# A change to a kernel

A Trainium2 kernel in raw Bass. Each change is traced through the code before it is run; then its result is given, and at the end why.

## The inputs

The reference program's inputs, by name, type and shape:

~~~text
x: float32 [32, 128, 128]
ctx_1024: float32 [32, 128, 128]
mask_Bx1xSxS2_if1: int32 [32, 1, 128, 128]
mask_BxS2_ik0: int32 [32, 128]
mask_BxS2xS_ik0: int32 [32, 128, 128]
L0_attn_WQ: float32 [128, 128]
L0_attn_WK: float32 [128, 128]
L0_attn_WV: float32 [128, 128]
L0_attn_WO: float32 [128, 128]
L0_xattn_w_q: float32 [128, 128]
L0_xattn_b_q: float32 [128]
L0_xattn_w_k: float32 [128, 128]
L0_xattn_b_k: float32 [128]
L0_xattn_w_v: float32 [128, 128]
L0_xattn_b_v: float32 [128]
L0_xattn_w_o: float32 [128, 128]
L0_xattn_b_o: float32 [128]
L0_ffn_Wg: float32 [128, 8]
L0_ffn_W1: float32 [8, 128, 256]
L0_ffn_W2: float32 [8, 256, 128]
L1_attn_slope_rate: float32 [8, 1, 1]
L1_attn_qkvu_w: float32 [512, 128]
L1_attn_qkvu_b: float32 [512]
L1_attn_out_w: float32 [128, 128]
L1_attn_out_b: float32 [128]
L1_attn_theta: float32 [8, 1, 16]
L1_ffn_expert_sel: float32 [64, 128]
L1_ffn_keys: float32 [64, 128, 128]
L1_ffn_values: float32 [64, 128, 128]
L2_attn_Wq: float32 [128, 128]
L2_attn_bq: float32 [128]
L2_attn_Wk: float32 [128, 128]
L2_attn_bk: float32 [128]
L2_attn_Wv: float32 [128, 128]
L2_attn_bv: float32 [128]
L2_attn_temperature: float32 [16, 1, 1]
L2_xattn_Wq: float32 [128, 128]
L2_xattn_bq: float32 [128]
L2_xattn_Wk: float32 [128, 128]
L2_xattn_bk: float32 [128]
L2_xattn_Wv: float32 [128, 128]
L2_xattn_bv: float32 [128]
L2_ffn_Wr: float32 [128, 8]
L2_ffn_Wi: float32 [8, 128, 128]
L2_ffn_Wo: float32 [8, 128, 128]
L3_attn_W_q: float32 [128, 128]
L3_attn_W_k: float32 [128, 128]
L3_attn_W_v: float32 [128, 128]
L3_attn_W_o: float32 [128, 128]
L3_attn_W_down_kv: float32 [128, 32]
L3_attn_W_up_k: float32 [32, 128]
L3_attn_W_up_v: float32 [32, 128]
L3_xattn_ln_w: float32 [128]
L3_xattn_ln_b: float32 [128]
L3_xattn_Wq: float32 [128, 512]
L3_xattn_Wkv: float32 [128, 1024]
L3_xattn_Wout: float32 [512, 128]
L3_ffn_w1: float32 [512, 128]
L3_ffn_b1: float32 [512]
L3_ffn_w2: float32 [128, 512]
L3_ffn_b2: float32 [128]
~~~

## The kernel

This version passes the check below. Parts that the changes do not touch are left out, as marked.

~~~python
import numpy as np
from contextlib import ExitStack
import concourse.bass as bass
import concourse.mybir as mybir
F32 = mybir.dt.float32
BF16 = mybir.dt.bfloat16
I32 = mybir.dt.int32
U32 = mybir.dt.uint32
ALU = mybir.AluOpType
ACT = mybir.ActivationFunctionType
AX = mybir.AxisListType.X
B, S, D = 32, 128, 128
G = 4
NG = B // G
GT = G * S
# ... lines 16 to 19 left out
ds = bass.ds
class Count:
    def __init__(self, sem):
        self.sem, self.base, self.per = sem, 0, 0
    def at(self, g, n):
        return self.sem, g * self.per + (self.base + n)
class Program:
# ... lines 27 to 33 left out
    def plan(self, **per):
        for name, n in per.items():
            self.count_of(name).per = n
        return [self.count_of(name) for name in per]
    def passed(self, passes):
        for s in self.counts.values():
            s.base += s.per * passes
            s.per = 0
def sb(p, ctx, name, shape, dt=F32):
    return ctx.enter_context(p.nc.sbuf_tensor(name, shape, dt))
class Chain:
    def __init__(self, eng, steps, g=0):
        self.eng, self.steps, self.g, self.n = eng, steps, g, 0
    def __call__(self, instruction):
        self.n += 1
        instruction.then_inc(self.steps.sem, 1)
        self.eng.wait_ge(*self.steps.at(self.g, self.n))
    def ends(self):
        assert self.n == self.steps.per, (self.steps.sem, self.n, self.steps.per)
def load_all(p):
    nc, ctx, ins = p.nc, p.ctx, p.inputs
    p.x = sb(p, ctx, "x_res", [128, B * D])
# ... lines 56 to 61 left out
    p.bank = [ctx.enter_context(nc.psum_tensor(f"bank{i}", [128, GT], F32)) for i in range(8)]
    p.w = {}
    def weight(name, shape, src=None):
        p.w[name] = sb(p, ctx, "w_" + name, shape)
        return p.w[name], ins[src or name]
# ... lines 67 to 74 left out
    rows = {"L0_xattn_b_v": 128, "L0_xattn_b_o": 128, "L1_attn_out_b": 128, "L2_attn_bk": 128,
            "L2_attn_bv": 128, "L2_xattn_bv": 128, "L3_ffn_b1": 512, "L3_ffn_b2": 128}
    for n, width in rows.items():
# ... lines 78 to 104 left out
    x_in, w_in, ones_m = (p.count_of(n) for n in ("x_in", "weights_in", "constant_steps"))
    with nc.Block(no_gpsimd_drain=True) as block:
        @block.sync
        def _(sp):
            for i in range(4):
                sp.dma_start(p.x[:, i * 1024:(i + 1) * 1024], ins["x"][:, i * 1024:(i + 1) * 1024]).then_inc(x_in.sem, 16)
            for t, src in loads:
                sp.dma_start(t[:], src).then_inc(w_in.sem, 16)
            sp.wait_ge(w_in.sem, 16 * len(loads))
        @block.gpsimd
        def _(pool):
# ... lines 116 to 120 left out
            for j in range(QUADS):
                rows = p.head_mask[32 * j:32 * j + 32, :]
                then(nc.gpsimd.affine_select(out=rows, in_=rows, compare_op=ALU.is_ge, fill=0.0, base=0,
                                             pattern=[[-HD, PER]], channel_multiplier=1))
                then(nc.gpsimd.affine_select(out=rows, in_=rows, compare_op=ALU.is_ge, fill=0.0, base=HD - 1,
                                             pattern=[[HD, PER]], channel_multiplier=-1))
        @block.vector
        def _(dve):
# ... lines 129 to 131 left out
            for b in range(B):
                nc.vector.bn_stats(p.stats[:, b, :], p.x[:, b * D:(b + 1) * D])
def norm_rows(p, name, again=None):
# ... lines 135 to 137 left out
    with ExitStack() as ctx:
        a, b, var, y, h, mean, root, veps = (
            sb(p, ctx, f"{name}_norm_{k}", [128, B]) for k in ("a", "b", "var", "y", "h", "mean", "root", "veps"))
        with nc.Block(no_gpsimd_drain=True) as block:
# ... lines 142 to 147 left out
            def _(dve):
# ... lines 149 to 162 left out
                then(v.tensor_scalar(b[:], b[:], 1.0 / D, None, ALU.mult))
# ... lines 164 to 178 left out
def rows_of_x(p, g, b, n=1):
    return p.x[:, ds(g * (G * D) + b * D, n * D)]
def normalise(p, dve, g, xn, xn_ready):
    for b in range(G):
        one = ds(g * G + b, 1)
        p.nc.vector.tensor_scalar(xn[:, b * D:(b + 1) * D], rows_of_x(p, g, b), p.rstd[:, one], p.shift[:, one],
                                  ALU.mult, ALU.add).then_inc(xn_ready.sem, 1)
def transpose_xn(p, pe, g, xn, xn_ready, bank, xnT_psum):
    for b in range(G):
        pe.wait_ge(*xn_ready.at(g, b + 1))
        last = p.nc.tensor.transpose(bank[:, b * S:(b + 1) * S], xn[:, b * D:(b + 1) * D], p.ident[:])
    last.then_inc(xnT_psum.sem, 1)
def row_statistics(p, dve, g, x_done):
    dve.wait_ge(*x_done.at(g, 1))
    for b in range(G):
        p.nc.vector.bn_stats(p.stats[:, ds(g * G + b, 1), :].rearrange("p a s -> p (a s)"), rows_of_x(p, g, b))
def batch(b):
    return slice(b * S, (b + 1) * S)
UNITS = 4 * G
def all_groups(eng, units):
    units(0, 0, UNITS, True, False)
    with eng.Fori(0, NG // 2 - 1) as i:
# ... lines 201 to 206 left out
def attention16(p, name, w_q, w_k, w_v, w_o=None, cross=False, b_q=None, b_k=None, b_v=None, b_o=None,
                scale=1.0, causal=False, where_mask=False, key_mask=False, decay=False):
    nc, ins = p.nc, p.inputs
    norm_rows(p, name)
    U = UNITS
    (xn_ready, xnT_psum, xnT_ready, q_psum, k_psum, v_psum, q_ready, k_ready, kmask_ready, v_ready, s_psum, max_ready,
     p_ready, t_psum, pt_ready, av_psum, r_ready, rT_psum, rT_ready, oT_ready, y_psum, x_done) = p.plan(
        xn_ready=G, xnT_psum=1, xnT_ready=1, q_psum=1, k_psum=1, v_psum=1, q_ready=1, k_ready=1, kmask_ready=U,
        v_ready=1, s_psum=U, max_ready=U, p_ready=U, t_psum=U, pt_ready=U, av_psum=G, r_ready=G,
        rT_psum=1, rT_ready=1, oT_ready=1, y_psum=1, x_done=1)
    ctx_in, mask_in, mask_ready, prep_ready = p.plan(ctx_in=16 * cross, mask_in=16 * (key_mask + 2 * where_mask),
                                                     mask_ready=(key_mask or 2 * where_mask), stage_prepared=0)
    raw_max, decayed, floor_steps, e_in, e_ready, z_psum, z_ready, ze_ready, sum_ready = p.plan(
# ... lines 220 to 222 left out
    r_steps, bias_added = p.plan(reciprocal_steps=G, bias_added=bool(b_o))
    w = p.w
    S_BANK, T_BANK, M_BANK, O_BANK = p.bank[0:4], p.bank[4:6], p.bank[6], p.bank[7]
    masked = causal or where_mask or key_mask
    with ExitStack() as ctx:
# ... lines 228 to 242 left out
        if where_mask:
# ... lines 244 to 246 left out
            z, ze = t("masked_v", [128, 2, GT]), t("masked_v_scaled", [128, G, D])
# ... lines 248 to 280 left out
        with nc.Block(no_gpsimd_drain=True) as block:
            if cross:
                @block.sync
                def _(sp):
                    def load(g):
                        sp.dma_start(ctxT[:], ins["ctx_T"][:, ds(g * GT, GT)]).then_inc(ctx_in.sem, 16)
                        if key_mask:
                            sp.dma_start(mask_q[:], ins["key_mask"].rearrange("(a b) k -> a b k", a=1)[:, ds(g * G, G), :]
                                         .to_broadcast([128, G, S])).then_inc(mask_in.sem, 16)
                        if where_mask:
                            sp.dma_start(mask_q[:].rearrange("p b k -> p (b k)"), ins["mask_qk"][:, ds(g * GT, GT)]).then_inc(mask_in.sem, 16)
                            sp.dma_start(mask_k[:], ins["mask_kq"][:, ds(g * GT, GT)]).then_inc(mask_in.sem, 16)
                    load(0)
                    with sp.Fori(1, NG) as g:
                        sp.wait_ge(*s_psum.at(g - 1, 1))
                        load(g)
# ... lines 297 to 324 left out
            def _(pe):
# ... lines 326 to 348 left out
                def values(g, a, b, first):
# ... lines 350 to 393 left out
                def outputs(g):
# ... lines 395 to 400 left out
                    last.then_inc(y_psum.sem, 1)
                def units(g, a, steps, first, last):
# ... lines 403 to 405 left out
                    for u in range(steps or AFTER):
# ... lines 407 to 412 left out
                        if u % 4 == 2 and not (first and u < 6) and not (not steps and u > 2):
                            h, ha, hu = before(g, a, u, 6)
                            values(h, ha, hu // 4, first)
# ... lines 416 to 468 left out
            def _(dve):
# ... lines 470 to 557 left out
                def add_output(g):
                    if b_o:
                        dve.wait_ge(*bias_added.at(g, 1))
                    dve.wait_ge(*y_psum.at(g, 1))
# ... lines 562 to 594 left out
class Router:
    def __init__(self, p, ctx, name, experts, kept, sigmoid=False, renormalise=False):
# ... lines 597 to 603 left out
        self.steps, self.logits_psum, self.logits_ready, self.scores_ready = p.plan(
# ... lines 605 to 618 left out
    def vector(self, dve, g, bank, gates, gates_ready):
# ... lines 620 to 651 left out
        for i in range(k):
            out = gates if i == 0 else self.part
            then(v.tensor_tensor(out[:], number, wide(self.where_f[:, :, i], n), ALU.is_equal))
            if i == 0:
                then(v.tensor_tensor(gates[:], gates[:], wide(self.top[:, :, 0], n), ALU.mult))
            else:
                then(v.tensor_tensor(self.part[:], self.part[:], wide(self.top[:, :, i], n), ALU.mult))
                last = v.tensor_tensor(gates[:], gates[:], self.part[:], ALU.add)
                if i < k - 1:
                    then(last)
        last.then_inc(gates_ready.sem, 1)
        then.ends()
def ffn_squared_relu(p, name):
    nc, ins, w = p.nc, p.inputs, p.w
    E, HALVES = 8, 2
    norm_rows(p, name)
    (xn_ready, xnT_psum, xnT_ready, h_psum, relu_ready, h_ready, y_psum, added, gates_ready, x_done) = p.plan(
        xn_ready=G, xnT_psum=1, xnT_ready=1, h_psum=E * HALVES, relu_ready=E * HALVES, h_ready=E * HALVES,
        y_psum=E, expert_added=E, gates_ready=1, x_done=1)
    w_in, prep = p.plan(expert_weights_in=0, stage_prepared=0)
    H_BANK, Y_BANK, L_BANK, M_BANK = p.bank[0:4], p.bank[4:6], p.bank[7], p.bank[6]
    with ExitStack() as ctx:
        t = lambda k, shape, dt=F32: sb(p, ctx, f"{name}_{k}", shape, dt)
        xn, xnT = front(p, name, ctx)
        w1, w2 = t("w1", [128, E, HALVES * 128]), t("w2", [128, E, HALVES, D])
        relu, h = t("relu", [128, 2, GT]), t("h", [128, 4, GT])
        gates = t("gates", [128, G, E])
        router = Router(p, ctx, name, E, 2, renormalise=True)
        with nc.Block(no_gpsimd_drain=True) as block:
            @block.sync
            def _(sp):
                sp.dma_start(w1[:], ins["L0_ffn_W1"]).then_inc(w_in.sem, 16)
                sp.dma_start(w2[:], ins["L0_ffn_W2"]).then_inc(w_in.sem, 16)
            @block.gpsimd
            def _(pool):
                Chain(pool, prep)(router.prepare(pool, prep))
                pool.wait_ge(*w_in.at(0, 32))
        prep.base += 1
        w_in.base += 32
        with nc.Block(no_gpsimd_drain=True) as block:
            @block.tensor
            def _(pe):
                mm = nc.tensor.matmul
                def up(g, e, a):
                    n = 2 * e + a
                    if n >= 4:
                        pe.wait_ge(*relu_ready.at(g, n - 3))
                    mm(H_BANK[n % 4][:], lhsT=w1[:, e, 128 * a:128 * a + 128], rhs=xnT[:], start=True, stop=True)\
                        .then_inc(h_psum.sem, 1)
                def down(g, e):
                    pe.wait_ge(*h_ready.at(g, 2 * e + 2))
                    if e >= 2:
                        pe.wait_ge(*added.at(g, e - 1))
                    for b in range(G):
                        for a in range(HALVES):
                            last = mm(Y_BANK[e % 2][:, batch(b)], lhsT=h[:, (2 * e + a) % 4, batch(b)], rhs=w2[:, e, a, :],
                                      start=(a == 0), stop=(a == 1))
                    last.then_inc(y_psum.sem, 1)
                with pe.Fori(0, NG) as g:
# ... lines 711 to 713 left out
                    for e in range(E):
                        up(g, e, 0)
                        up(g, e, 1)
                        if e:
                            down(g, e - 1)
                    down(g, E - 1)
            @block.scalar
            def _(act):
                nc.scalar.preload_act_table(ACT.Exp)
                with act.Fori(0, NG) as g:
# ... lines 724 to 726 left out
                    for n in range(E * HALVES):
                        act.wait_ge(*h_psum.at(g, n + 1))
                        if n >= 2:
                            act.wait_ge(*h_ready.at(g, n - 1))
                        nc.scalar.activation(relu[:, n % 2, :], H_BANK[n % 4][:], ACT.Relu).then_inc(relu_ready.sem, 1)
            @block.vector
            def _(dve):
                v = nc.vector
                def add_expert(g, e):
                    dve.wait_ge(*y_psum.at(g, e + 1))
                    if e:
                        dve.wait_ge(*added.at(g, e))
                    for b in range(G):
                        last = v.scalar_tensor_tensor(rows_of_x(p, g, b), Y_BANK[e % 2][:, batch(b)], gates[:, b, e:e + 1],
                                                      rows_of_x(p, g, b), ALU.mult, ALU.add)
                    last.then_inc(added.sem, 1)
                    if e == E - 1:
                        dve.wait_ge(*added.at(g, E))
                        v.tensor_copy(gates[:, 0, 0:1], gates[:, 0, 0:1]).then_inc(x_done.sem, 1)
                with dve.Fori(0, NG) as g:
                    normalise(p, dve, g, xn, xn_ready)
                    router.vector(dve, g, L_BANK, gates, gates_ready)
                    dve.wait_ge(*gates_ready.at(g, 1))
                    for n in range(E * HALVES):
                        dve.wait_ge(*relu_ready.at(g, n + 1))
                        if n >= 4:
                            dve.wait_ge(*y_psum.at(g, n // 2 - 1))
# ... lines 754 to 756 left out
                    add_expert(g, E - 1)
                    row_statistics(p, dve, g, x_done)
        p.passed(NG)
def ffn_linear_experts(p, name):
    nc, ins, w = p.nc, p.inputs, p.w
    E = 8
    norm_rows(p, name)
    xn_ready, xnT_psum, xnT_ready, y_psum, added, gates_ready, x_done = p.plan(
        xn_ready=G, xnT_psum=1, xnT_ready=1, y_psum=2 * G, expert_added=2 * G * 4, gates_ready=1, x_done=1)
    w_in, prep, product, copied = p.plan(expert_weights_in=0, stage_prepared=0, product_psum=0, product_ready=0)
    Y_BANK, L_BANK, M_BANK = p.bank[0:4], p.bank[7], p.bank[6]
    ORDER = [(0, 0), (1, 0), (0, 1), (1, 1), (2, 0), (3, 0), (2, 1), (3, 1)]
    with ExitStack() as ctx:
        t = lambda k, shape, dt=F32: sb(p, ctx, f"{name}_{k}", shape, dt)
        xn, xnT = front(p, name, ctx)
        wi, wo, wio = t("wiT", [128, E, 128]), t("wo", [128, E, D]), t("wio", [128, E, D])
        gates = t("gates", [128, G, E])
        router = Router(p, ctx, name, E, 2)
        with nc.Block(no_gpsimd_drain=True) as block:
            @block.sync
            def _(sp):
                sp.dma_start(wi[:], ins["L2_ffn_WiT"]).then_inc(w_in.sem, 16)
                sp.dma_start(wo[:], ins["L2_ffn_Wo"]).then_inc(w_in.sem, 16)
# ... lines 780 to 783 left out
            def _(pe):
                pe.wait_ge(*w_in.at(0, 32))
                for e in range(E):
# ... lines 787 to 794 left out
        w_in.base += 32
        product.base += 1
        with nc.Block(no_gpsimd_drain=True) as block:
            @block.tensor
            def _(pe):
                with pe.Fori(0, NG) as g:
# ... lines 801 to 803 left out
                    for n in range(2 * G):
                        b, i = ORDER[n]
                        if n >= 4:
                            pe.wait_ge(*added.at(g, 8 * ((n - 4) // 2) + 8))
                        nc.tensor.matmul(Y_BANK[(2 * b + i) % 4][:], lhsT=xnT[:, batch(b)],
                                         rhs=wio[:, 4 * i:4 * i + 4, :].rearrange("p e d -> p (e d)"),
                                         start=True, stop=True).then_inc(y_psum.sem, 1)
            @block.scalar
            def _(act):
                nc.scalar.preload_act_table(ACT.Exp)
                with act.Fori(0, NG) as g:
                    act.wait_ge(*xnT_psum.at(g, 1))
                    nc.scalar.activation(xnT[:], M_BANK[:], ACT.Copy).then_inc(xnT_ready.sem, 1)
                    router.scalar(act, g)
            @block.vector
            def _(dve):
                v = nc.vector
                with dve.Fori(0, NG) as g:
                    normalise(p, dve, g, xn, xn_ready)
                    router.vector(dve, g, L_BANK, gates, gates_ready)
                    dve.wait_ge(*gates_ready.at(g, 1))
                    n = 0
                    for n0 in (0, 4):
                        for i in range(2):
                            for e in range(4):
                                for b in (n0 // 2, n0 // 2 + 1):
                                    y = 2 * b + i
                                    if e == 0:
                                        dve.wait_ge(*y_psum.at(g, ORDER.index((b, i)) + 1))
                                    if n >= 2:
                                        dve.wait_ge(*added.at(g, n - 1))
                                    v.scalar_tensor_tensor(rows_of_x(p, g, b), Y_BANK[y % 4][:, batch(e)],
                                                           gates[:, b, 4 * i + e:4 * i + e + 1], rows_of_x(p, g, b),
                                                           ALU.mult, ALU.add).then_inc(added.sem, 1)
                                    n += 1
                    dve.wait_ge(*added.at(g, n))
                    v.tensor_copy(gates[:, 0, 0:1], gates[:, 0, 0:1]).then_inc(x_done.sem, 1)
                    row_statistics(p, dve, g, x_done)
        p.passed(NG)
def ffn_sigmoid_experts(p, name):
    nc, ins, w = p.nc, p.inputs, p.w
    E = 64
    norm_rows(p, name)
    xn_ready, xnT_psum, xnT_ready, gates_ready = p.plan(xn_ready=G, xnT_psum=1, xnT_ready=1, gates_ready=1)
    prep, = p.plan(stage_prepared=0)
    H_BANK, Y_BANK, L_BANK, M_BANK = p.bank[0:4], p.bank[4:8], p.bank[7], p.bank[6]
    with ExitStack() as ctx:
        t = lambda k, shape, dt=F32: sb(p, ctx, f"{name}_{k}", shape, dt)
        xn, xnT_now = front(p, name, ctx)
        gates_now = t("gates_now", [128, G, E])
        xnT, gates = t("xnT_all", [128, B * S]), t("gates", [128, B, E])
        keys, values = t("keys", [128, 2, 128]), t("values", [128, 2, D])
        relu = t("relu", [128, 4, GT])
        gate_now = t("gate_pair", [128, 2, B])
        router = Router(p, ctx, name, E, 4, sigmoid=True)
        with nc.Block(no_gpsimd_drain=True) as block:
            @block.gpsimd
            def _(pool):
                Chain(pool, prep)(router.prepare(pool, prep))
        prep.base += 1
        with nc.Block(no_gpsimd_drain=True) as block:
            @block.tensor
            def _(pe):
                with pe.Fori(0, NG) as g:
                    transpose_xn(p, pe, g, xn, xn_ready, M_BANK, xnT_psum)
                    pe.wait_ge(*xnT_ready.at(g, 1))
                    router.tensor(pe, g, xnT_now, w["L1_ffn_sel"], L_BANK)
            @block.scalar
            def _(act):
                nc.scalar.preload_act_table(ACT.Sigmoid)
                with act.Fori(0, NG) as g:
                    act.wait_ge(*xnT_psum.at(g, 1))
                    nc.scalar.activation(xnT_now[:], M_BANK[:], ACT.Copy).then_inc(xnT_ready.sem, 1)
                    nc.scalar.activation(xnT[:, ds(g * GT, GT)], M_BANK[:], ACT.Copy)
                    router.scalar(act, g)
            @block.vector
            def _(dve):
                with dve.Fori(0, NG) as g:
                    normalise(p, dve, g, xn, xn_ready)
                    router.vector(dve, g, L_BANK, gates_now, gates_ready)
# ... lines 884 to 954 stand in the diff
    with p.nc.Block(no_gpsimd_drain=True) as block:
        @block.vector
        def _(dve):
            for b in range(B):
                p.nc.vector.bn_stats(p.stats[:, b, :], p.x[:, b * D:(b + 1) * D])
def linear_attention(p, name):
    nc, ins, w = p.nc, p.inputs, p.w
    C1 = 6.28125
    C2 = float(np.round((2 * np.pi - C1) * 2 ** 20) / 2 ** 20)
    C3 = 2 * np.pi - C1 - C2
    ROUND = 1.5 * 2 ** 23
    norm_rows(p, name)
    (xn_ready, xnT_psum, xnT_ready, qk_psum, v_psum, u_psum, act_ready, turned, v_ready, u_ready, s_psum, e_ready, o_psum,
     uo_ready, sq_ready, ms_psum, y_psum, ms_in, root_ready, bias_added, tail, x_done) = p.plan(
        xn_ready=G, xnT_psum=1, xnT_ready=1, qk_psum=4, v_psum=1, u_psum=1, silu_ready=4, turned_ready=4, v_ready=G,
        u_ready=1, s_psum=16, masked_ready=16, av_psum=G, gated_ready=1, squares_ready=1, mean_square_psum=1, y_psum=1,
        variance_ready=1, root_ready=1, bias_added=1, tail_steps=1, x_done=1)
    prep, angle, sines = p.plan(stage_prepared=0, angle_steps=0, table_ready=0)
    M_BANK, Y_BANK, O_BANK = p.bank[6], p.bank[5], p.bank[7]
    V_BANK, U_BANK = p.bank[4], p.bank[5]
    with ExitStack() as ctx:
        t = lambda k, shape, dt=F32: sb(p, ctx, f"{name}_{k}", shape, dt)
        xn, xnT = front(p, name, ctx)
        silu, qk = t("silu", [128, 2, GT]), t("qk", [128, 4, GT])
        uT, uo, sq = t("uT", [128, GT]), t("uo", [128, GT]), t("sq", [128, GT])
        vpad = t("vpad", [128, G, 8 * 32])
        energy = t("energy", [128, 2, 8, S])
        keep = t("keep", [128, 8, S])
        table, pos, th, turns, whole = (t(k, [128, 2, S]) for k in ("table", "pos", "th", "turns", "whole"))
        quarter = t("quarter", [128, 1])
        ones = t("ones", [128, 1])
        veps, root, rs = t("veps", [128, G]), t("root", [128, G]), t("rs", [128, G])
        with nc.Block(no_gpsimd_drain=True) as block:
            @block.gpsimd
            def _(pool):
                then = Chain(pool, prep)
                then(nc.gpsimd.iota(pos[:], pattern=[[0, 2], [1, S]], base=0, channel_multiplier=0,
                                    allow_small_or_imprecise_dtypes=True))
                then(nc.gpsimd.memset(quarter[:], 1.0))
                for j in range(4):
                    rows = quarter[32 * j:32 * j + 32, :]
                    then(nc.gpsimd.affine_select(out=rows, in_=rows, compare_op=ALU.is_ge, fill=0.0, base=15,
                                                 pattern=[[0, 1]], channel_multiplier=-1))
                then(nc.gpsimd.memset(keep[:], 1.0))
                then(nc.gpsimd.affine_select(out=keep[:], in_=keep[:], compare_op=ALU.is_ge, fill=0.0, base=0,
                                             pattern=[[0, 8], [1, S]], channel_multiplier=-1))
                then(nc.gpsimd.memset(vpad[:], 0.0))
                then(nc.gpsimd.memset(ones[:], 1.0))
            @block.vector
            def _(dve):
                v = nc.vector
                then = Chain(dve, angle)
                dve.wait_ge(*prep.at(0, 8))
                for i in range(2):
                    then(v.tensor_scalar(th[:, i, :], pos[:, i, :], w["L1_attn_theta"][:, i:i + 1], None, ALU.mult))
                then(v.tensor_scalar(quarter[:], quarter[:], 0.25, None, ALU.mult))
                then(v.tensor_scalar(turns[:], th[:], 1 / (2 * np.pi), quarter[:], ALU.mult, ALU.add))
                then(v.tensor_scalar(whole[:], turns[:], ROUND, ROUND, ALU.add, ALU.subtract))
                for c in (C1, C2, C3):
                    then(v.scalar_tensor_tensor(th[:], whole[:], -c, th[:], ALU.mult, ALU.add))
                then(v.tensor_scalar(quarter[:], quarter[:], 2 * np.pi, None, ALU.mult))
                then(v.tensor_scalar(th[:], th[:], quarter[:], 3.1415925, ALU.add, ALU.min))
                then(v.tensor_scalar(th[:], th[:], -3.1415925, None, ALU.max))
                for h in range(8):
                    at = keep[:, 2 * (h % 4) + h // 4, :]
                    then(v.tensor_scalar(at, at, w["L1_attn_slope"][:, h:h + 1], None, ALU.mult))
            @block.scalar
            def _(act):
                act.wait_ge(*angle.at(0, 19))
                nc.scalar.activation(table[:], th[:], ACT.Sin)
                nc.scalar.activation(keep[:], keep[:], ACT.Exp)
        prep.base += 10
        angle.base += 19
        with nc.Block(no_gpsimd_drain=True) as block:
            @block.tensor
            def _(pe):
                mm = nc.tensor.matmul
                def scores(g, b, r):
                    u = 4 * b + r
                    if b > 0:
                        pe.wait_ge(*e_ready.at(g, u - 3))
                    rows = slice(32 * r, 32 * r + 32)
                    for i in range(2):
                        last = mm(p.bank[r][:, batch(i)], lhsT=qk[rows, 2 + i, batch(b)], rhs=qk[rows, i, batch(b)],
                                  start=True, stop=True)
                    last.then_inc(s_psum.sem, 1)
                def values(g, b):
# ... lines 1042 to 1049 left out
                with pe.Fori(0, NG) as g:
# ... lines 1051 to 1060 left out
                    for u in range(16):
                        scores(g, u // 4, u % 4)
                        if u % 4 == 3 and u > 3:
                            values(g, u // 4 - 1)
                    values(g, 3)
# ... lines 1066 to 1070 left out
                    for b in range(G):
                        last = mm(Y_BANK[:, batch(b)], lhsT=uo[:, batch(b)], rhs=w["L1_attn_out_w"][:], start=True, stop=True)
                    last.then_inc(y_psum.sem, 1)
            @block.scalar
            def _(act):
                with act.Fori(0, NG) as g:
# ... lines 1077 to 1091 left out
            def _(dve):
                v = nc.vector
                with dve.Fori(0, NG) as g:
# ... lines 1095 to 1116 left out
                    v.tensor_scalar(veps[:], M_BANK[:, 0:G], 1.0 / D, 1e-6, ALU.mult, ALU.add).then_inc(ms_in.sem, 1)
# ... lines 1118 to 1124 left out
                    dve.wait_ge(*y_psum.at(g, 1))
                    for b in range(G):
                        last = v.scalar_tensor_tensor(rows_of_x(p, g, b), Y_BANK[:, batch(b)], rs[:, b:b + 1], rows_of_x(p, g, b),
# ... lines 1128 to 1131 left out
def single_head(p, name):
    nc, ins = p.nc, p.inputs
    norm_rows(p, name)
    (ctx_in, rows_in, xn_ready, xnT_psum, xnT_ready, s_psum, max_ready, p_ready, t_psum, pt_ready, y_psum, r_steps, x_done) = p.plan(
        ctx_in=16, ctx_rows_in=16, xn_ready=G, xnT_psum=1, xnT_ready=1, s_psum=1, max_ready=1, p_ready=1, t_psum=1,
        pt_ready=1, y_psum=1, reciprocal_steps=1, x_done=1)
    with ExitStack() as ctx:
        t = lambda k, shape, dt=F32: sb(p, ctx, f"{name}_{k}", shape, dt)
        xn, xnT = front(p, name, ctx)
        ctxT, rows, probs, probsT = (t(k, [128, GT]) for k in ("ctxT", "ctx_rows", "probs", "probsT"))
        nmax, rsum, rrec = t("nmax", [128, G]), t("rsum", [128, G]), t("rrec", [128, G])
        with nc.Block(no_gpsimd_drain=True) as block:
            @block.sync
            def _(sp):
                def load(g):
                    sp.dma_start(ctxT[:], ins["ctx_T"][:, ds(g * GT, GT)]).then_inc(ctx_in.sem, 16)
                    sp.dma_start(rows[:], ins["ctx_rows"][:, ds(g * GT, GT)]).then_inc(rows_in.sem, 16)
                load(0)
                with sp.Fori(1, NG) as g:
                    sp.wait_ge(*y_psum.at(g - 1, 1))
                    load(g)
            @block.tensor
            def _(pe):
                with pe.Fori(0, NG) as g:
# ... lines 1156 to 1167 left out
                    for b in range(G):
                        last = nc.tensor.matmul(p.bank[2][:, batch(b)], lhsT=probsT[:, batch(b)], rhs=rows[:, batch(b)], start=True, stop=True)
                    last.then_inc(y_psum.sem, 1)
            @block.scalar
            def _(act):
                nc.scalar.preload_act_table(ACT.Exp)
                with act.Fori(0, NG) as g:
# ... lines 1175 to 1182 left out
            def _(dve):
                v = nc.vector
                with dve.Fori(0, NG) as g:
# ... lines 1186 to 1194 left out
                    dve.wait_ge(*y_psum.at(g, 1))
# ... lines 1196 to 1201 left out
def channel_attention(p, name):
    nc, ins, w = p.nc, p.inputs, p.w
    norm_rows(p, name)
    (xn_ready, xnT_psum, xnT_ready, q_psum, k_psum, v_psum, q_ready, k_ready, v_ready, vmask_ready, s_psum, max_ready,
     p_ready, r_steps, qpad_ready, av_psum, x_done) = p.plan(
        xn_ready=G, xnT_psum=1, xnT_ready=1, q_psum=1, k_psum=1, v_psum=1, q_ready=1, k_ready=1, v_ready=1,
        kmask_ready=UNITS, s_psum=UNITS, max_ready=UNITS, p_ready=UNITS, reciprocal_steps=G, qpad_ready=G, av_psum=G, x_done=1)
    prep, = p.plan(stage_prepared=0)
    S_BANK, M_BANK, O_BANK = p.bank[0:4], p.bank[6], p.bank[7]
    with ExitStack() as ctx:
# ... lines 1212 to 1231 left out
        with nc.Block(no_gpsimd_drain=True) as block:
# ... lines 1233 to 1247 left out
            def _(pe):
# ... lines 1249 to 1257 left out
                def values(g, b, first):
# ... lines 1259 to 1284 left out
                def units(g, a, steps, first, last):
# ... lines 1286 to 1288 left out
                    for u in range(steps or AFTER):
                        if steps:
                            scores(g, a, u, first)
                        if u % 4 == 2 and not (first and u < 6):
                            h, ha, hu = before(g, a, u, 6)
                            values(h, hu // 4, first)
# ... lines 1295 to 1324 left out
            def _(dve):
# ... lines 1326 to 1337 left out
                def front(g, a, step):
                    if step == 0:
                        normalise(p, dve, g, xn, xn_ready)
                    for i, out, bias, psum, ready in ((1, vv, "L2_attn_bv", v_psum, v_ready), (2, k, "L2_attn_bk", k_psum, k_ready)):
                        if step == i:
                            dve.wait_ge(*psum.at(g, 1))
                            v.tensor_tensor(out[:, a, :].rearrange("p (b c) -> p b c", b=G), M_BANK[:].rearrange("p (b c) -> p b c", b=G),
                                            w[bias][:].unsqueeze(1).to_broadcast([128, G, D]), ALU.add).then_inc(ready.sem, 1)
# ... lines 1346 to 1370 left out
def latent_weights(p):
    nc, w = p.nc, p.w
    sum_ready, down_psum, down_ready, up_psum = p.plan(latent_sum_ready=0, latent_psum=0, latent_ready=0, latent_up_psum=0)
    with ExitStack() as ctx:
        both, down = sb(p, ctx, "latent_both", [128, 128]), sb(p, ctx, "latent_down", [32, 128])
        with nc.Block(no_gpsimd_drain=True) as block:
# ... lines 1377 to 1380 left out
            def _(pe):
# ... lines 1382 to 1385 left out
                for i, n in enumerate(("L3_attn_W_up_k", "L3_attn_W_up_v")):
                    last = nc.tensor.matmul(p.bank[1][:, batch(i)], lhsT=down[:], rhs=w[n][:], start=True, stop=True)
                last.then_inc(up_psum.sem, 1)
            @block.scalar
            def _(act):
                act.wait_ge(*down_psum.at(0, 1))
                nc.scalar.activation(down[:], p.bank[0][0:32, 0:128], ACT.Copy).then_inc(down_ready.sem, 1)
# ... lines 1393 to 1398 left out
def support_attention(p, name):
    nc, ins, w = p.nc, p.inputs, p.w
    HEADS, HD3, CH = 8, 64, 4
    norm_rows(p, name, again=1e-5)
    (ctx_in, mask_in, xn_ready, xnT_psum, xnT_ready, q_psum, q_ready, k_psum, k_ready, v_psum, v_ready, named, order_psum,
     bias_ready, floor_steps, s_psum, raw_max, max_ready, shift_ready, e_ready, p_ready, t_psum, pt_ready, av_psum,
     r_steps, sum_ready, o_ready, oT_psum, oT_ready, y_psum, x_part, x_done) = p.plan(
# ... lines 1406 to 1408 left out
        masked_sum_steps=G, o_ready=G, oT_psum=G, oT_ready=G, y_psum=G, expert_added=G, x_done=1)
    prep, = p.plan(stage_prepared=0)
    T_BANK, O_BANK, M_BANK = p.bank[4:6], p.bank[6], p.bank[7]
    with ExitStack() as ctx:
# ... lines 1413 to 1432 left out
        with nc.Block(no_gpsimd_drain=True) as block:
            @block.sync
            def _(sp):
                def load(g):
                    sp.dma_start(ctxT[:], ins["ctx_T"][:, ds(g * GT, GT)]).then_inc(ctx_in.sem, 16)
                    sp.dma_start(mask[:], ins["visible"][:, ds(g * GT, GT)]).then_inc(mask_in.sem, 16)
                load(0)
                with sp.Fori(1, NG) as g:
                    sp.wait_ge(*v_psum.at(g - 1, 4))
                    sp.wait_ge(*named.at(g - 1, 1))
                    load(g)
            @block.tensor
            def _(pe):
                mm = nc.tensor.matmul
                def scores(g, b):
# ... lines 1448 to 1453 left out
                    for ch in range(CH):
                        for r in range(2):
                            rows = slice(64 * r, 64 * r + 64)
                            last = mm(banks[r][:, batch(ch)], lhsT=qT[rows, ch, batch(b)], rhs=kT[rows, ch, batch(b)],
                                      start=False, stop=(ch == CH - 1), skip_group_check=True)
                    last.then_inc(s_psum.sem, 1)
                def output(g, b):
# ... lines 1461 to 1481 left out
                    for ch in range(CH):
                        last = mm(p.bank[2 * (b % 2)][:, 0:D], lhsT=oT[:, b % 2, batch(ch)], rhs=w["L3_xattn_Wout"][:, ch, :],
                                  start=(ch == 0), stop=(ch == CH - 1))
                    last.then_inc(y_psum.sem, 1)
                with pe.Fori(0, NG) as g:
# ... lines 1487 to 1514 left out
            def _(act):
                nc.scalar.preload_act_table(ACT.Exp)
                with act.Fori(0, NG) as g:
# ... lines 1518 to 1549 left out
            def _(dve):
# ... lines 1551 to 1561 left out
                def output(g, b):
# ... lines 1563 to 1576 left out
                    dve.wait_ge(*y_psum.at(g, b + 1))
                    v.tensor_tensor(rows_of_x(p, g, b), rows_of_x(p, g, b), p.bank[2 * (b % 2)][:, 0:D], ALU.add).then_inc(x_part.sem, 1)
                with dve.Fori(0, NG) as g:
# ... lines 1580 to 1608 left out
def quantised_ffn(p, name):
    nc, ins, w = p.nc, p.inputs, p.w
# ... lines 1611 to 1613 left out
    (xn_ready, q_steps, qT_psum, qT_ready, h_psum, h_in, h_ready, sums_ready, am_ready, ms_in, root_ready, tail, q2_steps,
     t_psum, t_ready, y_psum, x_done, added_steps) = p.plan(
        xn_ready=G, quantise_steps=5 + G + 1, xnT_psum=1, xnT_ready=1, h_psum=G, relu_ready=G, h_ready=G, squares_ready=G,
        max_ready=G, variance_ready=1, root_ready=1, tail_steps=5, quantise_2_steps=2 * G, t_psum=G, pt_ready=G, y_psum=1,
        x_done=1, added_steps=G)
    w_in, prep, prep_sum, prep_psum, prep_steps = p.plan(expert_weights_in=0, stage_prepared=0, weight_sums_ready=0, product_psum=0, angle_steps=0)
    M_BANK, T_BANK, Y_BANK = p.bank[6], p.bank[4:6], p.bank[7]
    with ExitStack() as ctx:
        t = lambda k, shape, dt=F32: sb(p, ctx, f"{name}_{k}", shape, dt)
        xn = t("xn", [128, GT])
        w1, w2, q1, q2 = t("w1", [128, F]), t("w2", [128, CH * D]), t("q1", [128, F], BF16), t("q2", [128, CH * D], BF16)
# ... lines 1625 to 1630 left out
        with nc.Block(no_gpsimd_drain=True) as block:
            @block.sync
            def _(sp):
                sp.dma_start(w1[:], ins["L3_ffn_w1T"]).then_inc(w_in.sem, 16)
                sp.dma_start(w2[:], ins["L3_ffn_w2T"]).then_inc(w_in.sem, 16)
# ... lines 1636 to 1644 left out
            def _(dve):
                v = nc.vector
                then = Chain(dve, prep_steps)
                dve.wait_ge(*w_in.at(0, 32))
# ... lines 1649 to 1651 left out
                then(v.tensor_scalar(mean[:], M_BANK[:, 0:2], 1.0 / (F * D), 1e-5, ALU.mult, ALU.max))
# ... lines 1653 to 1658 left out
        for s, n in ((w_in, 32), (prep, 1), (prep_sum, 2), (prep_psum, 1), (prep_steps, 9)):
            s.base += n
        with nc.Block(no_gpsimd_drain=True) as block:
            @block.tensor
            def _(pe):
                mm = nc.tensor.matmul
                with pe.Fori(0, NG) as g:
# ... lines 1666 to 1670 left out
                    for b in range(G):
                        mm(p.bank[b][:], lhsT=xqT[:, batch(b)], rhs=q1[:], start=True, stop=True).then_inc(h_psum.sem, 1)
                    def second(b):
                        pe.wait_ge(*t_ready.at(g, b + 1))
                        for ch in range(CH):
                            last = mm(Y_BANK[:, batch(b)], lhsT=hqT[:, b % 2, batch(ch)], rhs=q2[:, batch(ch)],
# ... lines 1677 to 1687 left out
                    second(G - 1).then_inc(y_psum.sem, 1)
            @block.scalar
            def _(act):
                with act.Fori(0, NG) as g:
# ... lines 1692 to 1704 left out
            def _(dve):
                v = nc.vector
                with dve.Fori(0, NG) as g:
# ... lines 1708 to 1721 left out
                    for b in range(G):
                        dve.wait_ge(*h_psum.at(g, b + 1))
# ... lines 1724 to 1746 left out
                    dve.wait_ge(*y_psum.at(g, 1))
                    for b in range(G):
                        v.scalar_tensor_tensor(xn[:, batch(b)], Y_BANK[:, batch(b)], back2[:, b:b + 1], w["L3_ffn_b2"][:], ALU.mult, ALU.add)\
# ... lines 1750 to 1754 left out
def store_out(p, out):
    nc, stored = p.nc, p.count_of("out_stored")
    with nc.Block(no_gpsimd_drain=True) as block:
        @block.sync
        def _(sp):
            for i in range(4):
                sp.dma_start(out[:, i * 1024:(i + 1) * 1024], p.x[:, i * 1024:(i + 1) * 1024]).then_inc(stored.sem, 16)
            sp.wait_ge(stored.sem, 64)
# ... lines 1763 to 1769 left out
STAGES = [
# ... lines 1771 to 1782 left out
    lambda p: (latent_weights(p), attention16(p, "L3a", "L3_attn_W_q", "L3_K", "L3_V", "L3_attn_W_o", scale=D ** -0.5, decay=True)),
# ... lines 1784 to 1786 left out
def layouts(i):
    a = {k: np.asarray(v) for k, v in i.items()}
    T = lambda m: np.ascontiguousarray(m.T)
    rows = lambda m: np.ascontiguousarray(m.transpose(1, 0, 2)).reshape(128, -1)
    cols = lambda m: np.ascontiguousarray(m.transpose(2, 0, 1)).reshape(128, -1)
    o = {"x": rows(a["x"]), "ctx_T": cols(a["ctx_1024"]), "ctx_rows": rows(a["ctx_1024"])}
    m = a["mask_Bx1xSxS2_if1"][:, 0]
    o["mask_qk"], o["mask_kq"] = rows(m), cols(m)
    o["key_mask"] = a["mask_BxS2_ik0"]
    o["visible"] = rows(a["mask_BxS2xS_ik0"])
# ... lines 1797 to 1809 left out
    o["L1_ffn_keys"] = cols(a["L1_ffn_keys"].transpose(0, 2, 1))
    o["L1_ffn_values"] = rows(a["L1_ffn_values"])
    o["L3_ffn_w1T"] = T(a["L3_ffn_w1"])
    o["L3_ffn_w2T"] = rows(np.ascontiguousarray(a["L3_ffn_w2"].T).reshape(4, 128, 128))
# ... lines 1814 to 1829 left out
def kernel(**inputs):
# ... lines 1831 to 1835 left out
    out = nc.dram_tensor("out", (128, B * D), F32, kind="ExternalOutput").ap()
    build(nc, aps, out)
    got = run_bass_kernel_spmd(nc, [arrays], core_ids=[0]).results[0]["out"]
    return np.ascontiguousarray(got.reshape(128, B, D).transpose(1, 0, 2))
~~~

## The check

Each version is built for the chip and then run in the instruction-level simulator with its race detector on. The run must end, and the outputs must be finite and agree with the reference within bounds. A version can fail by a data race, a semaphore race, a deadlock, NaN or inf, wrong values, a read of memory that it has not written, or a refusal by the build. The simulator fills memory that was never written with NaN and refuses most reads of bytes that still belong to an earlier tile.

## Change 1, to the kernel above

~~~diff
--- before.py
+++ after.py
@@ -884,71 +884,79 @@
                     dve.wait_ge(*gates_ready.at(g, 1))
                     nc.vector.tensor_copy(gates[:, ds(g * G, G), :], gates_now[:])
         p.passed(NG)
-        w_in, h_psum, relu_ready, y_psum, added, gate_ready = p.plan(
-            expert_weights_in=64, h_psum=2 * NG, relu_ready=2 * NG, y_psum=2 * NG, expert_added=2 * NG, gates_ready=2)
+        *w_in, h_psum, relu_ready, y_psum, added, gate_ready = p.plan(
+            even_expert_weights_in=32, odd_expert_weights_in=32, h_psum=2 * NG, relu_ready=2 * NG, y_psum=2 * NG, expert_added=2 * NG, gates_ready=2)
+        def passes(eng, run):
+            run(0, True)
+            with eng.Fori(1, E // 2) as i:
+                run(i, False)
         with nc.Block(no_gpsimd_drain=True) as block:
             @block.sync
             def _(sp):
-                def load(i):
+                def run(i, first):
                     for a in range(2):
-                        sp.dma_start(keys[:, a, :], ins["L1_ffn_keys"][:, ds((2 * i + a) * 128, 128)]).then_inc(w_in.sem, 16)
-                        sp.dma_start(values[:, a, :], ins["L1_ffn_values"][:, ds((2 * i + a) * D, D)]).then_inc(w_in.sem, 16)
-                load(0)
-                with sp.Fori(1, E // 2) as i:
-                    sp.wait_ge(*y_psum.at(i - 1, 2 * NG))
-                    load(i)
+                        if not first:
+                            sp.wait_ge(*y_psum.at(i - 1, NG * (a + 1)))
+                        sp.dma_start(keys[:, a, :], ins["L1_ffn_keys"][:, ds((2 * i + a) * 128, 128)]).then_inc(w_in[a].sem, 16)
+                        sp.dma_start(values[:, a, :], ins["L1_ffn_values"][:, ds((2 * i + a) * D, D)]).then_inc(w_in[a].sem, 16)
+                passes(sp, run)
             @block.tensor
             def _(pe):
                 mm = nc.tensor.matmul
-                def up(i, n):
-                    if n >= 4:
+                def up(i, n, first):
+                    if n % NG == 0:
+                        pe.wait_ge(*w_in[n // NG].at(i, 32))
+                    if not (first and n < 4):
                         pe.wait_ge(*relu_ready.at(i, n - 3))
                     mm(H_BANK[n % 4][:], lhsT=keys[:, n // NG, :], rhs=xnT[:, (n % NG) * GT:(n % NG + 1) * GT],
                        start=True, stop=True).then_inc(h_psum.sem, 1)
-                def down(i, n):
+                def down(i, n, first):
                     pe.wait_ge(*relu_ready.at(i, n + 1))
-                    if n >= 4:
+                    if not (first and n < 4):
                         pe.wait_ge(*added.at(i, n - 3))
                     for b in range(G):
                         last = mm(Y_BANK[n % 4][:, batch(b)], lhsT=relu[:, n % 4, batch(b)], rhs=values[:, n // NG, :],
                                   start=True, stop=True)
                     last.then_inc(y_psum.sem, 1)
-                with pe.Fori(0, E // 2) as i:
-                    pe.wait_ge(*w_in.at(i, 64))
+                def run(i, first):
                     for n in range(2 * NG):
-                        up(i, n)
+                        up(i, n, first)
                         if n >= 2:
-                            down(i, n - 2)
-                    down(i, 2 * NG - 2)
-                    down(i, 2 * NG - 1)
-                    pe.wait_ge(*added.at(i, 2 * NG))
+                            down(i, n - 2, first)
+                    down(i, 2 * NG - 2, first)
+                    down(i, 2 * NG - 1, first)
+                passes(pe, run)
             @block.scalar
             def _(act):
-                with act.Fori(0, E // 2) as i:
+                def run(i, first):
                     for n in range(2 * NG):
                         act.wait_ge(*h_psum.at(i, n + 1))
-                        if n >= 4:
+                        if not (first and n < 4):
                             act.wait_ge(*y_psum.at(i, n - 3))
                         nc.scalar.activation(relu[:, n % 4, :], H_BANK[n % 4][:], ACT.Relu).then_inc(relu_ready.sem, 1)
+                passes(act, run)
             @block.vector
             def _(dve):
                 v = nc.vector
-                with dve.Fori(0, E // 2) as i:
-                    for a in range(2):
-                        v.tensor_copy(gate_now[:, a, :], gates[:, :, ds(2 * i + a, 1)].rearrange("p b a -> p (b a)"))\
-                            .then_inc(gate_ready.sem, 1)
-                    dve.wait_ge(*gate_ready.at(i, 2))
+                def run(i, first):
                     for n in range(2 * NG):
+                        a = n // NG
+                        if n % NG == 0:
+                            if not first:
+                                dve.wait_ge(*added.at(i - 1, NG * (a + 1)))
+                            v.tensor_copy(gate_now[:, a, :], gates[:, :, ds(2 * i + a, 1)].rearrange("p b a -> p (b a)"))\
+                                .then_inc(gate_ready.sem, 1)
+                            dve.wait_ge(*gate_ready.at(i, a + 1))
                         dve.wait_ge(*y_psum.at(i, n + 1))
-                        if n >= NG:
+                        if not (first and n < NG):
                             dve.wait_ge(*added.at(i, n - NG + 1))
                         for b in range(G):
                             k = (n % NG) * G + b
                             rows = p.x[:, k * D:(k + 1) * D]
-                            last = v.scalar_tensor_tensor(rows, Y_BANK[n % 4][:, batch(b)], gate_now[:, n // NG, k:k + 1],
+                            last = v.scalar_tensor_tensor(rows, Y_BANK[n % 4][:, batch(b)], gate_now[:, a, k:k + 1],
                                                           rows, ALU.mult, ALU.add)
                         last.then_inc(added.sem, 1)
-                    dve.wait_ge(*added.at(i, 2 * NG))
+                passes(dve, run)
         p.passed(E // 2)
         all_statistics(p)
 def all_statistics(p):
~~~

### Trace

1. The hunks, in order.
 - Plan: `expert_weights_in=64` becomes `even_expert_weights_in=32, odd_expert_weights_in=32`, starred into the list `w_in`. The other five counts keep their values.
 - `passes`: pass 0 is written out with `first=True`, then `Fori(1, E // 2)`.
 - Sync: each half `a` of `keys`/`values` waits for `y_psum.at(i - 1, NG * (a + 1))` and increments its own semaphore.
 - Tensor: the weight wait moves to n = 0 and n = 8. Waits with n < 4 now exist on later passes. The final wait for `added` is removed. Banks 0-3 and 4-7.
 - Scalar: the `y_psum` wait also covers n < 4 on later passes; `relu` has four slots.
 - Vector: the gate copy is done per half, a cross-pass wait on `added` protects rows of `x`, and the closing wait is removed.

2. Unpacking and constants. NG = 8, G = 4, E = 64, so 16 units per pass and 32 passes. `plan` returns seven counts for seven keywords: the star takes the first two, and `h_psum` to `gate_ready` take the remaining five, matching the keyword order. The body of `count_of` is left out, so creation of the two new semaphores is not visible; `plan` calls it with every name alike. `at(i, n)` gives `16*i + base + n` for the unit counts, `32*i + base + 32` for weights and `2*i + base + a + 1` for gates. `p.passed(E // 2)` adds 32 times `per`, which equals one written-out pass plus 31 looped ones. `expert_weights_in` now receives no increments here and has no per, so its base stays true for later stages.

3. Weights arriving. Pass 0: the sync engine issues keys 0 and values 0 on the even semaphore, keys 1 and values 1 on the odd one. `up(0, 0)` waits for even 32, `up(0, 8)` for odd 32. Could 32 be reached with one transfer incomplete? Only two transfers of 16 exist on each semaphore until the next pass's load. The Trainium skill's DMA page warns that two DMAs in flight sharing one semaphore can satisfy an intermediate count; here the wait is for the full sum of both, so both have landed. The pass 1 even load waits for `y_psum` 8, and `down(0, 7)` raising it lies after the even wait in the tensor stream, so the next increments cannot fill the earlier count. The odd case is identical with 16. With a single shared semaphore this half-by-half wait would have been ambiguous; the split closes it.

4. Weights overwritten. Does the even load of pass 1 run over a read of `keys[:, 0, :]` or `values[:, 0, :]`? The readers are `up` 0-7 and `down` 0-7. The stream is up 8, down 6, up 9, down 7. Count 8 comes from down 7, which waited for `relu_ready` 8, itself after `h_psum` 8, so up 7 has finished. Matmuls complete in program order by the tensor-engine page, so down 0-6 are also finished. The odd load waits for 16, raised by down 15. Middle pass i = 10: the even load waits for 16*9 + 8 = 152, the odd one for 160. Closed.

5. H banks. `up(i, n)` waits for `relu_ready` 16i + n - 3. For i = 1, n = 0 that is 13, the activation of unit 12 of pass 0, the last reader of bank 0. n = 3 gives 16, unit 15, bank 3. n = 4 gives 17, unit 0 of pass 1, bank 0. At i = 31, n = 15 it is 508, unit 11 of that pass. In pass 0 units 0-3 find the banks free of earlier users, since the earlier phase ran in a previous Block.

6. `relu` slots. The activation of (i, n) waits for `y_psum` 16i + n - 3, the `down` of unit n - 4. For i = 1, n = 0 it is 13, down 12, the last reader of slot 0. Before the change the tensor engine's closing wait for `added` held all this back; the new condition `not (first and n < 4)` puts the wait in its place. The data side: `act.wait_ge(*h_psum.at(i, n + 1))` for the bank and `relu_ready.at(i, n + 1)` before down.

7. Y banks. `down(i, n)` waits for `added` 16i + n - 3. For i = 1, n = 0: 13, the vector work of unit 12 on bank 4. The increment sits on the fourth `scalar_tensor_tensor`; do the earlier three precede it? The PSUM page calls the vector queue strict FIFO, so the earlier bank reads have ended. The vector engine waits for `y_psum` 16i + n + 1 before reading, so no bank is used by two engines.

8. Rows of `x`. Unit n updates rows (n % 8)*4 to +3. The previous writer is n - 8. The wait is `added` 16i + n - 7. For i = 1, n = 0 it is 9, unit 8 of pass 0, exactly the prior writer. n = 7 gives 16, unit 15. n = 8 gives 17, unit 0 of pass 1. In pass 0, n < 8 first touches rows from an earlier Block. The four rows within one unit are disjoint. Read-after-write on the vector engine needs a semaphore, and it has one here.

9. Gates. At n = 0 of pass i the copy into `gate_now[:, 0, :]` waits for `added` 16(i-1) + 8, and at n = 8 the copy into half 1 waits for 16(i-1) + 16. The readers of half 0 in the previous pass are units 0-7, of half 1 units 8-15, all covered. Then `gate_ready` 2i + 1 or 2i + 2 is waited for, and the only increments outstanding are those copies in order. The column is `2 * i + a`: 0, 1 in pass 0 and 62, 63 in pass 31, inside 64. The scalar index `k` runs 0-31 inside B = 32.

10. Deadlock. Does any wait point forward? Tensor at (1, 0): even weights, needing `y_psum` 8; `relu_ready` 13, needing h 13 and y 9. Down (1, 0): relu 17, needing h 17 and y 13, all issued earlier in the tensor stream; `added` 13, needing y 13. Up (1, 8): odd weights, needing y 16, raised by down (0, 15), already issued. The sync engine waits for y 8, then 16, then 24, monotone. The vector engine waits for y in order. No cycle appears, and the last loads (i = 31) are consumed by the tensor waits at `at(31, 32)`.

11. Removed closing waits. Tensor lost `added` 16 and vector lost `added.at(i, 2 * NG)`. Who now orders the last `x` update before `all_statistics`, whose `bn_stats` reads `p.x` with no wait? A new Block stands between. The argument `no_gpsimd_drain=True` also names only gpsimd as exempt. This same boundary covers the last `x` rows.

12. Legality. No new operand kind, memory or shape appears; `keys[:, a, :]`, the register offset `ds(2 * i + a, 1)` and `i - 1` were used before. Negative constants such as base - 7 occur only with i at least 1, so the target is at least base + 9. SBUF size is unchanged.

13. Weighing. No fault was found. The riskiest new access is the early reload of `keys[:, 0, :]` and `values[:, 0, :]` while the odd half still computes; `sp.wait_ge(*y_psum.at(i - 1, NG * (a + 1)))` with the split semaphores closes it. The remaining uncertainty is the unprinted `count_of` and the Block end. Forecast: the version passes.

Verdict before the run: it passes the check (chance of passing: 91 in 100).

### Result

The version passed the check.

## Why change 1 passed

A near version failed with a semaphore race:

~~~text
SemaphoreRace: PE (I-8157) waits for semaphore $148 expert_weights_in >= 64, which can be met by SP (I-8117) (incremented it to 48), SP (I-8118) (incremented it to 64) and also by SP (I-8119) (incremented it to 80), SP (I-8120) (incremented it to 96): on hardware the wait may pass after either.
~~~

From that version to this one:

~~~diff
--- before.py
+++ after.py
@@ -885,6 +885,6 @@
                     nc.vector.tensor_copy(gates[:, ds(g * G, G), :], gates_now[:])
         p.passed(NG)
-        w_in, h_psum, relu_ready, y_psum, added, gate_ready = p.plan(
-            expert_weights_in=64, h_psum=2 * NG, relu_ready=2 * NG, y_psum=2 * NG, expert_added=2 * NG, gates_ready=2)
+        *w_in, h_psum, relu_ready, y_psum, added, gate_ready = p.plan(
+            even_expert_weights_in=32, odd_expert_weights_in=32, h_psum=2 * NG, relu_ready=2 * NG, y_psum=2 * NG, expert_added=2 * NG, gates_ready=2)
         def passes(eng, run):
             run(0, True)
@@ -898,6 +898,6 @@
                         if not first:
                             sp.wait_ge(*y_psum.at(i - 1, NG * (a + 1)))
-                        sp.dma_start(keys[:, a, :], ins["L1_ffn_keys"][:, ds((2 * i + a) * 128, 128)]).then_inc(w_in.sem, 16)
-                        sp.dma_start(values[:, a, :], ins["L1_ffn_values"][:, ds((2 * i + a) * D, D)]).then_inc(w_in.sem, 16)
+                        sp.dma_start(keys[:, a, :], ins["L1_ffn_keys"][:, ds((2 * i + a) * 128, 128)]).then_inc(w_in[a].sem, 16)
+                        sp.dma_start(values[:, a, :], ins["L1_ffn_values"][:, ds((2 * i + a) * D, D)]).then_inc(w_in[a].sem, 16)
                 passes(sp, run)
             @block.tensor
@@ -906,5 +906,5 @@
                 def up(i, n, first):
                     if n % NG == 0:
-                        pe.wait_ge(*w_in.at(i, 32 * (n // NG) + 32))
+                        pe.wait_ge(*w_in[n // NG].at(i, 32))
                     if not (first and n < 4):
                         pe.wait_ge(*relu_ready.at(i, n - 3))
~~~

The riskiest spot is the first weight wait of each pass, `pe.wait_ge(*w_in[n // NG].at(i, 32))`. In pass 0 the sync engine issues all four loads with no wait between them, so both halves are in flight together.

In the near version all four raised `expert_weights_in`. `ffn_squared_relu` had already advanced that semaphore by `w_in.base += 32`, so the loads take it to 48, 64, 80 and 96, as the message prints for I-8117 to I-8120. The wait `>= 64` is therefore likely the even-half wait at n = 0 (32 + 32). The odd half's increments can fill it before `keys[:, 0, :]` and `values[:, 0, :]` have landed.

The deciding rule is in the message, and the Trainium skill's DMA page agrees: DMAs in flight that share a semaphore can satisfy an intermediate count.

In this version `.then_inc(w_in[a].sem, 16)` puts two loads on each semaphore per pass, and the wait asks for their full sum. The next even load needs `y_psum` 8, raised by down 7. That follows the even wait in the tensor stream, so no later increment can meet the wait. The odd half does the same with 16. The kernel before the change used one semaphore safely because it waited for all 64 and reloaded only after `y_psum` 16.

On a chip. No chip run of this version is shown, and a pass in the simulator leaves that open.

The trace in hindsight. The forecast was right. Step 3 decided it: "With a single shared semaphore this half-by-half wait would have been ambiguous; the split closes it", which is what the near run shows. Step 4's reload bounds, 8 and 16 (152 and 160 at i = 10), recount correctly, as do 13, 508 and 9 in steps 5 to 8. Step 2 left `count_of` open and step 11 inferred the end of a Block from uses in the passing code; both rested on unprinted code. The pass settles for the simulator that the two new semaphores work and that `bn_stats` is ordered after the last update of `x`.

To carry over. When one wait for several DMA loads is split into waits for parts of them, check whether loads of another part can be in flight on the same semaphore at that wait, with increments not ordered after those it counts; if so, give each part its own semaphore and wait for its full sum.
